# A change to a kernel

A Trainium2 kernel in raw Bass. Each change is traced through the code before it is run; then its result is given, and at the end why.

## The inputs

From the reference program:

~~~python
kernel_name = 'mk_lm_tower_d1_tok_ids512_r4_9efc51'
~~~

The reference program's inputs, by name, type and shape:

~~~text
x: int32 [32, 128]
itok_BS_0_21: int32 [32, 128]
L0_tok_W_embed: float32 [22, 128]
L0_tok_W_proj: float32 [128, 128]
L0_tok_b_proj: float32 [128]
L0_tok_W_gap: float32 [256]
L0_tok_b_gap: float32 [1]
L0_attn_Wq: float32 [8, 16]
L0_attn_Wk: float32 [8, 16]
L0_attn_Wv: float32 [8, 16, 16]
L0_attn_Wm: float32 [128, 128]
L0_ffn_Wg: float32 [128, 8]
L0_ffn_W: float32 [8, 128, 512]
L0_ffn_V: float32 [8, 128, 512]
L0_ffn_W2: float32 [8, 512, 128]
~~~

## The kernel

This version passes the check below. Parts that the changes do not touch are left out, as marked.

~~~python
import concourse.bass as bass
from concourse import mybir
from contextlib import ExitStack
def tower(nc, tok_x, tok_y, we_t, w_proj, b_proj, w_gap, b_gap, iota66, wqk_pl, wv_bd, w_m, w_g, w_up, v_up, w_down,
          eye, below, head_mask, row_consts, rank8, region0, out):
    f32 = mybir.dt.float32
    i32 = mybir.dt.int32
    ALU = mybir.AluOpType
    ACT = mybir.ActivationFunctionType
    AX = mybir.AxisListType
    NB, T, E = 32, 128, 128
    NV = we_t.shape[1]
    H = T // 2
    ROWS = 26
# ... lines 15 to 23 left out
    X0 = 2.0 ** -60
    LN2 = 0.6931471805599453
    LNX0 = 60.0 * LN2
# ... lines 27 to 29 left out
    with ctx:
        def sb(name, shape, dt=f32):
            return ctx.enter_context(nc.sbuf_tensor(name, shape, dt))
# ... lines 33 to 36 left out
        th_dram = nc.dram_tensor("th_dram", (2, NB, T, T), f32).ap()
        g_dram = nc.dram_tensor("g_dram", (2, NB, T, T), f32).ap()
        x_dram = nc.dram_tensor("x_dram", (2, NB, T, T), f32).ap()
        REG = NB * T + 128
        NX, F = 8, 512
        FC = F // 128
        NH, HD = 8, 16
        NQ = NB // 4
        TILES = 2 * NB * T // 128 + NX - 1
# ... lines 46 to 52 stand in the diff
        xd_dram = nc.dram_tensor("xd_dram", (NX * REG + 128, ROW), f32).ap()
        y_dram = nc.dram_tensor("y_dram", (2 * NB * T, E), f32).ap()
        fr, bf16 = mybir.dt.float32r, mybir.dt.bfloat16
        V3 = 3 * NV
        wet_sb = sb("wet_sb", [E, NV])
        wproj_sb = sb("wproj_sb", [E, E])
        bproj_sb = sb("bproj_sb", [E, 1])
        wgap_sb = sb("wgap_sb", [E, 2])
# ... lines 61 to 63 left out
        nvt = sb("nvt", [128, NB])
        zdiag = sb("zdiag", [128, NB])
        ones_f = sb("ones_f", [128, 128])
        thf = sb("thf", [T, NB, T])
        h1 = thf
        wqk_sb = sb("wqk_sb", [E, 32])
        wm_sb = sb("wm_sb", [E, E])
        wg_sb = sb("wg_sb", [E, NX])
        eye_sb = sb("eye_sb", [128, 128])
        below_sb = sb("below_sb", [128, 128], bf16)
        ones_sb = sb("ones_sb", [128, 128], bf16)
        mask_sb = sb("mask_sb", [128, NH])
# ... lines 76 to 83 stand in the diff
        ps = pb("ps", [128, 8, 512])
        align = ExitStack()
        def al(name, shape, dt=f32):
            return align.enter_context(nc.sbuf_tensor(name, shape, dt))
        D = al("D", [128, 6 * H + 2 * RT * (H + 1) + (STEPS + RING + 3 * ROWS) * H])
        at, parts = 0, []
        for shape in ((2, 2, H), (2, H), (RT, H + 1), (RT, H + 1), (STEPS, H), (RING, H), (ROWS, 3, H)):
# ... lines 91 to 93 left out
            part = D[:, at:at + size]
            at += size
# ... lines 96 to 98 left out
        free = D[:, at - (RING + 3 * ROWS) * H:at]
        tokx = TH[0:V3, SKEW:SKEW + NB * T // H, :].rearrange("p a c -> p (a c)").bitcast(i32)
        toky = free[0:NV, 0:NB * T].bitcast(i32)
        gy = free[0:V3, 0:NB * T // 2].bitcast(bf16)
        ohx, ohy = (free[0:n, NB * T * k // 2:NB * T * (k + 1) // 2].bitcast(bf16) for k, n in ((2, V3), (3, NV)))
        ye = al("ye", [128, H + 2], i32)
        te = al("te", [128, H + 2])
        yz = al("yz", [128, 1], i32)
        tz = al("tz", [128, 1])
        xz = al("xz", [128, 1])
        lz = al("lz", [128, 1])
        mz = al("mz", [128, 1])
# ... lines 111 to 117 stand in the diff
        gpart = al("gpart", [NV, 3, NV], bf16)
        gleft = al("gleft", [NV, 2, NV])
        uv = al("uv", [NV, 2])
        cnt = al("cnt", [NV, 2, 4, NB])
        thr = al("thr", [T, NB, T])
# ... lines 123 to 125 left out
        wdn = sb("wdn", [128, NX, FC, E])
# ... lines 127 to 131 left out
        h0q = [sb(f"h0q{k}", [T, 4, T]) for k in range(2)]
        gb = sb("gb", [T, 4, T])
        xf = sb("xf", [T, 4, T])
        xb = sb("xb", [T, 4, T])
        stage = [sb(f"stage{k}", [128, F]) for k in range(2)]
        x1 = [sb(f"x1{k}", [T, 4, T]) for k in range(2)]
# ... lines 138 to 150 left out
        pay = [sb(f"pay{k}", [128, 4, 2, ROW]) for k in range(2)]
        st6 = sb("st6", [128, 4, 6])
        mv = sb("mv", [128, 2, 4, 2])
        r1 = sb("r1", [128, 2, 2, 4])
# ... lines 155 to 171 stand in the diff
        tilesf = sb("tilesf", [128, TILES])
        tilf = sb("tilf", [128, 2, TILES])
        past = sb("past", [128, TILES, NX])
        ones8 = sb("ones8", [128, NX])
        xrow = [stage[k // 2][:, ROW * (k % 2):ROW * (k % 2) + ROW] for k in range(4)]
# ... lines 177 to 182 left out
        dest = sb("dest", [128, 4], i32)
# ... lines 184 to 229 left out
        s_rkc = sem("s_rkc")
        s_xcl = sem("s_xcl")
        s_const = sem("s_const")
        s_consts = sem("s_consts")
        s_ldq = [sem(f"s_ldq{q}") for q in range(NQ)]
        s_half = sem("s_half")
        s_h0 = sem("s_h0")
        s_ldx = [sem(f"s_ldx{q}") for q in range(NQ)]
# ... lines 238 to 242 left out
        s_hx = sem("s_hx")
# ... lines 244 to 267 left out
        s_ex = sem("s_ex")
        s_msk = sem("s_msk")
        s_rkp = sem("s_rkp")
        s_slot = sem("s_slot")
        s_pay = sem("s_pay")
        s_pad0 = sem("s_pad0")
        s_table = sem("s_table")
        s_counts = sem("s_counts")
        s_padw = sem("s_padw")
# ... lines 277 to 288 left out
        s_yl = [sem(f"s_yl{q}") for q in range(NQ)]
# ... lines 290 to 292 left out
        def need(eng, s, n):
            if n > 0:
                eng.wait_ge(s, n)
# ... lines 296 to 333 left out
        STEPS_OF_ATTENTION = range(-18, START + UNROLLED)
        def pair(piece, n, ahead):
            if 0 <= n + ahead < NB:
                piece(n + ahead)
# ... lines 338 to 343 stand in the diff
            return n // 2
        def at_tile(k):
            return slice(k, k + 1) if isinstance(k, int) else bass.ds(k, 1)
# ... lines 347 to 351 left out
        def _(sp):
            sp.dma_start(toky[:], tok_y.partition_broadcast(NV)).then_inc(s_tok, 16)
            sp.dma_start(tokx[:], tok_x.partition_broadcast(V3)).then_inc(s_tokx, 16)
            sp.wait_ge(s_thf, NQ)
            sp.wait_ge(s_thr, NQ)
# ... lines 357 to 369 left out
            def store_rows(c, first, end):
                for h in range(2):
# ... lines 372 to 375 left out
                    at = slot_of(c, lo - c * ROWS + 1)
                    for d in range(2):
# ... lines 378 to 380 left out
                        sp.dma_start(lane_rows(x_dram, d, h, lo, hi),
                                     X[lanes, at:at + hi - lo, 1:H + 1]).then_inc(s_lst[c], 16)
# ... lines 383 to 391 left out
            def load_gauge(q):
# ... lines 393 to 395 left out
                sp.dma_start(h0q[q % 2][:], g_dram[0, b].rearrange("b i j -> i b j")).then_inc(s_ldq[q], 16)
                sp.dma_start(gb[:], g_dram[1, b].rearrange("b i j -> i b j")).then_inc(s_ldq[q], 16)
            def load_linear(q):
                need(sp, s_h0, q)
                b = slice(4 * q, 4 * q + 4)
                sp.dma_start(xf[:], x_dram[0, b].rearrange("b i j -> i b j")).then_inc(s_ldx[q], 16)
                sp.dma_start(xb[:], x_dram[1, b].rearrange("b i j -> i b j")).then_inc(s_ldx[q], 16)
            def load_weights(c):
                kind, e = c // NX, c % NX
                need(sp, s_whi, c - 1)
                need(sp, s_wlo, c - 1)
# ... lines 407 to 409 left out
            for n in STEPS_OF_ATTENTION:
                quad(load_linear, n, 14)
                quad(load_gauge, n, 17)
                if 0 <= n + 3 < CHUNKS:
                    load_weights(n + 3)
                if CHUNKS <= n < CHUNKS + NX:
                    load_down(n - CHUNKS)
            sp.wait_ge(s_pad0, 2)
# ... lines 418 to 428 stand in the diff
                sp.wait_ge(s_table, tables)
            def load(k, c):
                row = sp.value_load(tili[0:1, 0, bass.ds(k, 1)] if not isinstance(k, int) else tili[0:1, 0, k:k + 1],
                                    min_val=0, max_val=NX * REG)
                if not (isinstance(k, int) and k < 4):
                    sp.wait_ge(s_xcp, k - 3)
                    sp.wait_ge(s_dest, k - 3)
# ... lines 436 to 447 stand in the diff
            for k in range(ROUNDS_END, TILES):
                load(k, k % 4)
            for c in range(4):
                sp.wait_ge(s_ys[c], 16 * len(range(c, TILES, 4)))
            for q in range(NQ):
                b = slice(4 * q, 4 * q + 4)
# ... lines 454 to 456 left out
            for q in range(NQ):
                b = slice(4 * q, 4 * q + 4)
                sp.wait_ge(s_fin, 2 * q + 2)
                sp.dma_start(out[b].rearrange("b i j -> i b j"), h1[:, b, :]).then_inc(s_out, 16)
            sp.wait_ge(s_out, 16 * NQ)
        @block.tensor
        def _(pe):
# ... lines 464 to 497 left out
            nc.tensor.matmul(ps[:, 0, 0:NB], ones_f[64:96, :], zdiag[64:96, :], start=True, stop=True).then_inc(s_zp, 1)
# ... lines 499 to 546 left out
            def turn_heads(q):
                pe.wait_ge(s_on, 4 * q + 4)
                pe.wait_ge(s_xnt, min(q + 4, NQ))
# ... lines 550 to 560 left out
            def turn_inputs(q):
                pe.wait_ge(s_x3, q + 1)
                pe.wait_ge(s_ont, min(q + 2, NQ))
                need(pe, s_rkc, q)
                for k in range(4):
                    m = nc.tensor.transpose(ps[:, 0, T * k:T * k + T], pay[q % 2][:, k, 0, 0:E], eye_sb[:])
                m.then_inc(s_x3tp, 1)
            def gate_logits(q):
                pe.wait_ge(s_x3t, q + 1)
                pe.wait_ge(s_qk, min(q + 5, NQ))
                need(pe, s_msk, q)
                for k in range(4):
                    m = nc.tensor.matmul(ps[:, 2, 256 + NX * k:256 + NX * k + NX], x3t[:, T * k:T * k + T], wg_sb[:],
                                         start=True, stop=True)
                m.then_inc(s_lgp, 1)
# ... lines 576 to 585 stand in the diff
                    pe.wait_ge(s_xc, k)
                    pe.wait_ge(s_xcl, k)
                nc.tensor.transpose(ps[:, 6, 0:T], xrow[c][:, 0:E], eye_sb[:]).then_inc(s_xcp, 1)
            def up(k, c, e):
                pe.wait_ge(s_xc, k + 1)
                pe.wait_ge(s_xcl, k + 1)
                for n, hi, lo, free in ((3, wup_hi, wup_lo, s_silu), (4, vup_hi, vup_lo, s_hid)):
                    if not (isinstance(k, int) and k < 1):
                        pe.wait_ge(free, k)
                    m = three(ps[:, n, :], (xcol_hi[c % 2], xcol_lo[c % 2]),
                              [w[:, bass.ds(e, 1), :].rearrange("p e f -> p (e f)") for w in (hi, lo)])
                    m.then_inc(s_up, 1)
            def turn(k, c):
                pe.wait_ge(s_hid, k + 1)
                if not (isinstance(k, int) and k < 1):
                    pe.wait_ge(s_ht, k)
                for n in range(FC):
                    m = nc.tensor.transpose(ps[:, 5, T * n:T * n + T], hid[c % 2][:, T * n:T * n + T],
                                            eye_sb[:])
                m.then_inc(s_htp, 1)
            def down(k, c, e):
                pe.wait_ge(s_ht, k + 1)
                if not (isinstance(k, int) and k < 1):
                    pe.wait_ge(s_y, k)
                for n in range(FC):
                    m = nc.tensor.matmul(ps[:, 7, 0:E], hidt[c % 2][:, T * n:T * n + T],
                                         wdn[:, bass.ds(e, 1), n, :].rearrange("p e n -> p (e n)"),
                                         start=(n == 0), stop=(n == FC - 1))
                m.then_inc(s_dn, 1)
            def experts_begin():
# ... lines 616 to 619 left out
                pe.wait_ge(s_sq, NB)
                pe.wait_ge(s_mn, NB)
                pe.wait_ge(s_on, NB)
            expert = {}
            def expert_of(k):
                return pe.value_load(tili[0:1, 1, at_tile(k)], min_val=0, max_val=NX - 1)
            def pe_tiles(first, count):
                places = range(count)
                expert = {0: expert_of(first)}
                for n in places:
# ... lines 630 to 634 left out
                    if n < 2 and (not isinstance(k, int) or k >= 2):
                        expert[n - 2] = expert_of(k - 2)
                    if not isinstance(k, int) or 1 <= k < TILES + 1:
                        turn(k - 1, (c + 3) % 4)
                    if n + 1 < count and (not isinstance(k, int) or k + 1 < TILES):
                        expert[n + 1] = expert_of(k + 1)
                    if not isinstance(k, int) or k >= 2:
                        down(k - 2, (c + 2) % 4, expert[n - 2])
            pe.wait_ge(s_const, 16 * 10)
            pe.wait_ge(s_consts, 5)
            pe.wait_ge(s_wraw, 1)
            for n in STEPS_OF_ATTENTION:
# ... lines 647 to 652 stand in the diff
                quad(ranks, n, -14)
                quad(project, n, 6)
                quad(turn_inputs, n, -11)
                quad(merge, n, -7)
# ... lines 657 to 671 stand in the diff
            pe_tiles(ROUNDS_END, TILES - ROUNDS_END + 2)
        @block.scalar
        def _(act):
# ... lines 675 to 677 left out
            for dst, src in ((wqk_sb[:], wqk_pl), (raw_v[:], wv_bd), (raw_m[:], w_m),
                             (wg_sb[:], w_g), (eye_sb[:], eye), (raw_below[:], below), (mask_sb[:], head_mask),
                             (rowc_sb[:], row_consts), (rank8_sb[:], rank8), (region_sb[:], region0)):
                act.dma_start(dst, src).then_inc(s_const, 16)
            nc.scalar.preload_act_table_set("natural_log_exp_and_others")
            for q in range(8):
                act.wait_ge(s_gyp, q + 1)
                nc.scalar.activation(gy[:, 512 * q:512 * q + 512], ps[0:V3, q, :], ACT.Copy, scale=-1.0).then_inc(s_gy, 1)
# ... lines 686 to 692 left out
            nc.scalar.activation(wm_sb[:], ps[:, 1, 0:E], ACT.Copy).then_inc(s_wraw, 1)
            act.wait_ge(s_gap, 1)
            act.wait_ge(s_init, 3)
            def coefficients(i, k):
                s = i * ROWS + k
                act.wait_ge(s_diff, 2 * s + 1)
                nc.scalar.activation(weights_of(i * ROWS + k)[:, 0, :], C3[:, k, 0, :], ACT.Exp, bias=n2a[:, 0:1]).then_inc(s_coef, 1)
                act.wait_ge(s_diff, 2 * s + 2)
                nc.scalar.activation(weights_of(i * ROWS + k)[:, 1:3, :], C3[:, k, 1:3, :], ACT.Exp).then_inc(s_coef, 1)
# ... lines 702 to 717 left out
            for i in range(BLKS):
                if i > 0:
                    act.wait_ge(s_ren, 4 * i)
                    first = slot_of(i, 0)
                    edge(beside(M[64:128, first + SKEW, 0:1], X[64:128, first + SKEW, 0:1]),
                         beside(M[0:64, first, H:H + 1], X[0:64, first, H:H + 1]))
# ... lines 724 to 728 left out
            nc.scalar.activation(lz[64:96, :], xz[64:96, :], ACT.Ln, scale=2.0 ** 60).then_inc(s_zl, 1)
            def root(k, c, n):
                act.wait_ge(s_var, k)
                nc.scalar.activation(lnv[:, c, 0:n, :], var[:, c, 0:n, :], ACT.Ln).then_inc(s_lnv, 1)
                act.wait_ge(s_lnv, k)
                nc.scalar.activation(r1[:, c, 0:n, :], lnv[:, c, 0:n, :], ACT.Exp, scale=-0.5).then_inc(s_root, 1)
# ... lines 735 to 746 stand in the diff
                need(act, s_qkp, q - 1)
                nc.scalar.activation(xnt[q % 2][:], ps[:, 0, :], ACT.Copy).then_inc(s_xnt, 1)
            def values(q):
                need(act, s_o, 4 * q - 4)
# ... lines 751 to 753 left out
            def qk_high(q):
                act.wait_ge(s_qkp, q + 1)
                need(act, s_qk, q)
# ... lines 757 to 774 left out
            def heads_high(q):
                act.wait_ge(s_ontp, q + 1)
                need(act, s_rp, q)
                nc.scalar.activation(ont[:], ps[:, 0, :], ACT.Copy).then_inc(s_ont, 1)
            def copy_inputs(q):
                act.wait_ge(s_x3, q + 1)
                need(act, s_sent, q - 1)
                nc.scalar.activation(pay[q % 2][:, :, 1, 0:E], pay[q % 2][:, :, 0, 0:E], ACT.Copy).then_inc(s_x3c, 1)
            def inputs(q):
                act.wait_ge(s_x3tp, q + 1)
                need(act, s_lgp, q)
# ... lines 786 to 792 stand in the diff
                nc.scalar.activation(hi, staged, ACT.Copy).then_inc(s_whi, 1)
            def columns(k, c):
                act.wait_ge(s_xcp, k + 1)
# ... lines 796 to 815 left out
            for n in STEPS_OF_ATTENTION:
                quad(heads_high, n, -6)
                quad(tokens_high, n, 7)
                quad(inputs, n, -12)
                pair(exponentials, n, 1)
                quad(posterior, n, 12)
                quad(root_first, n, 10)
                quad(qk_high, n, 5)
                quad(values, n, 2)
                pair(square, n, 2)
# ... lines 826 to 832 stand in the diff
                    columns(0, 0)
                k = n - START
                if 0 <= k < UNROLLED:
                    act_tile(k, k % 4, head=True)
            with act.Fori(UNROLLED, ROUNDS_END, 4) as t:
                for c in range(4):
                    act_tile(t + c, c)
            for k in range(ROUNDS_END, TILES + 1):
                act_tile(k, k % 4, tail=max(0, k - TILES + 2))
        @block.gpsimd
        def _(pool):
            pool.memset(padt[:], 0.0).then_inc(s_pad0, 1)
            pool.wait_ge(s_pad0, 1)
# ... lines 846 to 852 stand in the diff
            pool.memset(ones_f[:], 1.0).then_inc(s_init, 1)
            pool.wait_ge(s_init, 1)
            pool.memset(M[0:64, 0, 1:H + 1], NEG)
# ... lines 856 to 861 left out
            for i in range(BLKS):
                for k in range(ROWS):
                    s, at = i * ROWS + k, slot_of(i, k)
                    n = N[:, s % RING, :]
                    pool.wait_ge(s_add, i * ADDS + k + 1)
                    pool.tensor_tensor(C3[:, k, 0:2, :], shifted(M, at, 1, 2),
                                       bass.AP(tensor=n.tensor, offset=n.offset,
                                               ap=[n.ap[0], [H, 1], [0, 2], [1, H]]),
                                       ALU.subtract).then_inc(s_diff, 1)
# ... lines 871 to 876 stand in the diff
                pool.wait_ge(s_slot, q + 1)
                pool.wait_ge(s_x3c, q + 1)
                pool.wait_ge(s_pay, q + 1)
                for k in pairs:
                    for j in range(2):
                        pool.indirect_dma_start(xd_dram, bass.IndirectOffsetOnAxis(slot[:, q, j, k:k + 1], 0),
                                                pay[q % 2][:, k, j, :], None).then_inc(s_sc[2 * k + j], 16)
# ... lines 884 to 887 left out
            def sent(q):
# ... lines 889 to 892 left out
                pool.engine_nop().then_inc(s_sent, 1)
            def scatter(k, c):
# ... lines 895 to 897 left out
                pool.indirect_dma_start(y_dram, bass.IndirectOffsetOnAxis(dest[:, c:c + 1], 0), yrow[c], None,
                                        bounds_check=2 * NB * T - 1, oob_is_err=False).then_inc(s_ys[c], 16)
# ... lines 900 to 914 left out
        def _(dve):
            chain = [0]
            def link(ins):
                chain[0] += 1
                ins.then_inc(s_dv, 1)
                dve.wait_ge(s_dv, chain[0])
            V_ = nc.vector
            dve.wait_ge(s_small, 1)
            V_.tensor_scalar(zt[:], ps[:, 0, 0:NV], bproj_sb[:, 0:1], None, ALU.add).then_inc(s_smallv, 1)
# ... lines 924 to 950 left out
            V_.tensor_scalar(n2a[:], ps[:, 0, 0:1], -2.0 / T, bgap2[:, 0:1], ALU.mult, ALU.add).then_inc(s_gap, 1)
            dve.wait_ge(s_consts, 2)
            V_.tensor_copy(tokf[:], tokid[:])
            V_.tensor_copy(run[:, 0, :], region_sb[:]).then_inc(s_consts, 1)
            dve.wait_ge(s_gap, 1)
            dve.wait_ge(s_init, 3)
            dve.wait_ge(s_consts, 3)
            def row(t, s):
                return cells(t, s, 1, H + 1)
            for i in range(BLKS):
                def best_from_above(k):
                    at = slot_of(i, k)
# ... lines 963 to 965 left out
                    nc.vector.scalar_tensor_tensor(above(k), cells(M, at, 0, H), n2a[:, 0:1], row(M, at),
                                                   ALU.add, ALU.max).then_inc(s_above, 1)
                def weigh(k):
                    at = slot_of(i, k)
# ... lines 970 to 975 left out
                    nc.vector.tensor_tensor(U[:, k % 2], x, weights_of(i * ROWS + k)[:, 0:2, :], ALU.mult).then_inc(s_weigh, 1)
                def best_of_row(k):
                    s, at = i * ROWS + k, slot_of(i, k + 1)
# ... lines 979 to 983 left out
                    nc.vector.tensor_tensor_scan(row(M, at), above(k), TH[:, s, :], cells(M, at, 0, 1),
                                                 ALU.max, ALU.subtract).then_inc(s_row, 1)
                def sums(of_n, of_v):
# ... lines 987 to 995 left out
                    if of_v is None:
                        nc.vector.tensor_tensor(n, m, th, ALU.add).then_inc(s_add, 1)
                    elif of_n is None:
                        nc.vector.tensor_tensor(v, u, w, ALU.add).then_inc(s_add, 1)
                    else:
                        nc.vector.tensor_tensor(beside(v, n), beside(u, m), beside(w, th), ALU.add).then_inc(s_add, 1)
                def sum_of_row(k):
                    at = slot_of(i, k + 1)
# ... lines 1004 to 1006 left out
                    nc.vector.tensor_tensor_scan(row(X, at), weights_of(i * ROWS + k)[:, 2, :], V[:, k % 2, :], cells(X, at, 0, 1),
                                                 ALU.mult, ALU.add).then_inc(s_lin, 1)
# ... lines 1009 to 1019 left out
                if i < BLKS - 1:
# ... lines 1021 to 1028 left out
                    nc.vector.tensor_scalar(te[:], ye[:], -float(X0_BITS), LN2 / ONE, ALU.add, ALU.mult).then_inc(s_ren, 1)
# ... lines 1030 to 1032 left out
                    nc.vector.tensor_tensor(from_row(M, 2), from_row(M, 0), te[:], ALU.add).then_inc(s_ren, 1)
# ... lines 1034 to 1041 left out
            link(V_.tensor_scalar(tz[ends, :], yz[ends, :], -float(X0_BITS), LN2 / ONE, ALU.add, ALU.mult))
            link(V_.scalar_tensor_tensor(mz[ends, :], tz[ends, :], n2a[ends, 0:1], M[ends, z, H:H + 1], ALU.add, ALU.add))
            dve.wait_ge(s_zl, 1)
            total = lz[ends, 0:1]
            V_.scalar_tensor_tensor(zdiag[ends, :],
                                    bass.AP(tensor=total.tensor, offset=total.offset, ap=[total.ap[0], [0, NB]]),
                                    mz[ends, 0:1], eye_sb[ends, ends], ALU.add, ALU.mult).then_inc(s_zd, 1)
            def over(a, n):
                return bass.AP(tensor=a.tensor, offset=a.offset, ap=[a.ap[0], a.ap[1], [0, n]])
# ... lines 1051 to 1057 stand in the diff
                for k in range(4):
                    m = V_.scalar_tensor_tensor(h[:, k, :], h[:, k, :], nvt[:, 4 * q + k:4 * q + k + 1],
                                                gb[:, k, ::-1], ALU.add, ALU.add)
                m.then_inc(s_e2, 1)
# ... lines 1062 to 1072 stand in the diff
                link(m)
                for k in range(4):
                    m = V_.bn_aggr(mv[:, c, k, :], st6[:, k, :])
                link(m)
                m = V_.tensor_scalar(var[:, c, 0, :], mv[:, c, :, 1], EPS, None, ALU.add)
                if c == 0:
                    link(m)
                    m = V_.scalar_tensor_tensor(var[:, 0, 1, :], var[:, 0, 0, :], EPS, mv[:, 0, :, 1], ALU.mult, ALU.add)
                m.then_inc(s_var, 1)
            rounds = [0]
            def inverse_roots(c, n):
# ... lines 1084 to 1110 stand in the diff
                link(V_.scalar_tensor_tensor(qk_x[:], qk_hi[:].bitcast(f32), rowc_sb[:, 0:1], ps[:, 2, 0:T],
                                             ALU.mult, ALU.add))
                V_.tensor_scalar(qs[q % 2][:], qk_x[:], rowc_sb[:, 1:2], rowc_sb[:, 2:3], ALU.mult, ALU.add)
                link(V_.tensor_scalar(qk_k[:], qk_x[:], rowc_sb[:, 3:4], rowc_sb[:, 4:5], ALU.mult, ALU.add))
                V_.tensor_tensor(kx[q % 2][:].rearrange("p (h s) -> p h s", s=T), each(qk_k[:], NH),
                                 over(mask_sb[:], T), ALU.mult).then_inc(s_qk, 1)
            def nearest(n):
                dve.wait_ge(s_d, n + 1)
                need(dve, s_p, n - 2)
                link(V_.tensor_reduce(rc[:, 0, :], ps[:, 3:5, :].rearrange("p a (h s) -> p (a h) s", s=T),
                                      AX.X, ALU.min, apply_absolute_value=True))
                V_.scalar_tensor_tensor(mn[:, n % 3, :], rc[:, 0, :], 1.0 / HD ** 0.5, rc[:, 0, :],
                                        ALU.mult, ALU.mult).then_inc(s_mn, 1)
# ... lines 1124 to 1128 left out
            def normalise(n):
                q, k = n // 4, n % 4
                dve.wait_ge(s_o, n + 1)
                need(dve, s_ontp, q - 1)
                o = ps[:, 7, 0:NH * (HD + 1)].rearrange("p (h d) -> p h d", d=HD + 1)
                link(V_.reciprocal(rc[:, 1, :], o[:, :, HD]))
                V_.tensor_tensor(on[q % 2][:, k, :].rearrange("p (h d) -> p h d", d=HD), o[:, :, 0:HD],
                                 over(rc[:, 1, :], HD), ALU.mult).then_inc(s_on, 1)
            def residual(q):
                dve.wait_ge(s_rp, q + 1)
# ... lines 1139 to 1144 stand in the diff
                inverse_roots(1, 1)
                need(dve, s_sent, q - 1)
                for k in range(4):
                    m = V_.tensor_scalar(pay[q % 2][:, k, 0, 0:E], h1[:, 4 * q + k, :], mv[:, 1, k, 0:1], r1[:, 1, 0, k:k + 1],
                                         ALU.subtract, ALU.mult)
                m.then_inc(s_x3, 1)
            def pick(src, k):
                link(V_.tensor_reduce(top[:, k, :], src, AX.X, ALU.max))
                link(V_.tensor_tensor(eq[:], src, over(top[:, k, :], NX), ALU.is_equal))
# ... lines 1154 to 1228 stand in the diff
                                 ALU.mult, ALU.min).then_inc(s_table, 1)
            def hidden(k, c):
                dve.wait_ge(s_silu, k + 1)
                dve.wait_ge(s_up, 2 * k + 2)
                if not (isinstance(k, int) and k < 2):
                    dve.wait_ge(s_htp, k - 1)
                V_.tensor_tensor(hid[c % 2], act_up[c % 2], ps[:, 4, :], ALU.mult).then_inc(s_hid, 1)
            def destination(k, c):
# ... lines 1237 to 1240 left out
                V_.tensor_copy(dest[:, c:c + 1], xrow[c][:, E:E + 1]).then_inc(s_dest, 1)
            def column_low(k, c):
# ... lines 1243 to 1245 left out
                V_.tensor_tensor(xcol_lo[c % 2], ps[:, 6, 0:T], xcol_hi[c % 2].bitcast(f32),
                                 ALU.subtract).then_inc(s_xcl, 1)
            def gated(k, c):
# ... lines 1249 to 1251 left out
                V_.tensor_scalar(yrow[c], ps[:, 7, 0:E], rowgate[:, c:c + 1], None, ALU.mult).then_inc(s_y, 1)
# ... lines 1253 to 1260 left out
                    gated(k - 2, (c + 2) % 4)
            for n in STEPS_OF_ATTENTION:
                quad(read_ranks, n, -15)
# ... lines 1264 to 1284 stand in the diff
                if 0 <= k < UNROLLED:
                    dve_tile(k, k % 4, head=True)
            with dve.Fori(UNROLLED, ROUNDS_END, 4) as t:
                for c in range(4):
                    dve_tile(t + c, c)
            for k in range(ROUNDS_END, TILES + 2):
                dve_tile(k, k % 4, tail=max(0, k - TILES + 2))
            for q in range(NQ):
                b = slice(4 * q, 4 * q + 4)
                dve.wait_ge(s_yl[q], 32)
                V_.tensor_tensor(h1[:, b, :], h1[:, b, :], ya[q], ALU.add).then_inc(s_fin, 1)
                dve.wait_ge(s_fin, 2 * q + 1)
                V_.tensor_tensor(h1[:, b, :], h1[:, b, :], yb[q], ALU.add).then_inc(s_fin, 1)
def kernel(**inputs):
# ... lines 1299 to 1315 left out
    NH, HD = wq.shape
# ... lines 1317 to 1320 left out
        for part in range(2):
# ... lines 1322 to 1326 left out
    part = p % 32 // NH
# ... lines 1328 to 1348 left out
~~~

## The check

Each version is built for the chip and then run in the instruction-level simulator with its race detector on. The run must end, and the outputs must be finite and agree with the reference within bounds. A version can fail by a data race, a semaphore race, a deadlock, NaN or inf, wrong values, a read of memory that it has not written, or a refusal by the build. The simulator fills memory that was never written with NaN and refuses most reads of bytes that still belong to an earlier tile. The race detector takes semaphore waits and drains, with what follows from them, as order. Queue order serves between TensorE's matmuls and transposes, except in the row-tile case below; on another engine it does not order a compute instruction's write after an earlier compute instruction's read, whatever the distance. It also counts as data races, when nothing orders them, two engines on one PSUM bank and 32-partition quadrant, reads included; two matmuls from different row tiles of one tiling mode into one bank and quadrant; and two Pool instructions in which different Q7 cores both read or both write the same 16 partitions, the cores being counted from each operand's start partition. A wait on an engine's compute instruction covers its earlier compute instructions. Most reads of SBUF or PSUM bytes last written under another tensor's name are refused, padding included.

## Change 1, to the kernel above

~~~diff
--- before.py
+++ after.py
@@ -46,7 +46,7 @@
         HALF = NB // 2
         EARLY = 2 * HALF * T // 128 - NX + 1
         START, UNROLLED = NB + 1, 28
-        TABLE_AT, PADS_AT = HALF + 13, 19
+        TABLE_AT, PADS_AT = HALF + 13, 16
         ROUNDS_END = UNROLLED + (TILES - UNROLLED) // 8 * 8
         ROW = E + 2
         EPS = 1e-5
@@ -76,8 +76,8 @@
         rowc_sb = sb("rowc_sb", [128, 5])
         rank8_sb = sb("rank8_sb", [128, NX])
         region_sb = sb("region_sb", [128, NX])
-        run = sb("run", [128, NB + 1, NX])
-        tokf = sb("tokf", [128, 2, NB])
+        run = sb("run", [128, NQ + 1, NX])
+        tokf = sb("tokf", [128, NB, 2])
         padt = sb("padt", [128, ROW])
         tili = sb("tili", [128, 4, TILES + 8], i32)
         tl = sb("tl", [128, 6, NX])
@@ -111,7 +111,7 @@
         raw_v = al("raw_v", [E, E])
         raw_m = al("raw_m", [E, E])
         raw_below = al("raw_below", [128, 128])
-        tokid = al("tokid", [128, 2, NB], i32)
+        tokid = al("tokid", [128, NB, 2], i32)
         bgap2 = al("bgap2", [128, 1])
         zt = al("zt", [E, NV])
         gm = al("gm", [NV, NV])
@@ -155,17 +155,16 @@
         var = sb("var", [128, 2, 2, 4])
         lnv = sb("lnv", [128, 2, 2, 4])
         nwt = sb("nwt", [128, 2, 4])
+        hs = sb("hs", [128, 2, 4])
         mn = sb("mn", [128, 3, NH])
         rc = sb("rc", [128, 2, NH])
-        lg = sb("lg", [128, 4, NX])
         lg2 = sb("lg2", [128, 4, NX])
         eq = sb("eq", [128, 4, NX])
         ohk = sb("ohk", [128, 2, 4, NX])
-        msk = sb("msk", [128, 4, NX], bf16)
+        msk = sb("msk", [128, 5, NX], bf16)
         top = sb("top", [128, 2, 4])
         first = sb("first", [128, 4])
         gate = sb("gate", [128, 2, 4])
-        ranks = sb("ranks", [128, 2 * 4 * NX])
         rank = sb("rank", [128, 4, NX])
         slotf = sb("slotf", [128, 2, 4])
         slot = sb("slot", [128, NQ, 2, 4], i32)
@@ -338,6 +337,13 @@
         def quad(piece, n, ahead):
             if (n + ahead) % 4 == 0 and 0 <= n + ahead < NB:
                 piece((n + ahead) // 4)
+        def late(piece, n, ahead, by):
+            q = (n + ahead) // 4
+            if (n + ahead) % 4 == 0 and 0 <= q < NQ // 2:
+                piece(q)
+            q = (n + ahead - by) // 4
+            if (n + ahead - by) % 4 == 0 and NQ // 2 <= q < NQ:
+                piece(q)
         def pta(n):
             return n + (n + 1) // 2
         def ptd(n):
@@ -418,11 +424,10 @@
             sp.dma_start(xd_dram[NX * REG:NX * REG + 128, :], padt[:]).then_inc(s_padw, 16)
             sp.wait_ge(s_whi, CHUNKS)
             sp.wait_ge(s_wlo, CHUNKS)
-            def pads():
+            def pad(e):
                 sp.wait_ge(s_counts, 1)
-                for e in range(NX):
-                    row = sp.value_load(tili[0:1, 2, e:e + 1], min_val=0, max_val=NX * REG)
-                    sp.dma_start(xd_dram[bass.ds(row, 128), :], padt[:]).then_inc(s_padw, 16)
+                row = sp.value_load(tili[0:1, 2, e:e + 1], min_val=0, max_val=NX * REG)
+                sp.dma_start(xd_dram[bass.ds(row, 128), :], padt[:]).then_inc(s_padw, 16)
             def rows_sent(quads, tables):
                 for k in range(8):
                     sp.wait_ge(s_sc[k], 16 * quads)
@@ -436,12 +441,12 @@
                 sp.dma_start(xrow[c], xd_dram[bass.ds(row, 128), :]).then_inc(s_xr[c], 16)
             rows_sent(HALF // 4, 1)
             for k in range(UNROLLED):
-                if k == PADS_AT:
-                    pads()
                 if k == EARLY:
                     rows_sent(NQ, 2)
                     sp.wait_ge(s_padw, 16 * (NX + 1))
                 load(k, k % 4)
+                if 0 <= k - PADS_AT < NX:
+                    pad(k - PADS_AT)
             with sp.Fori(UNROLLED, ROUNDS_END, 4) as t:
                 for c in range(4):
                     load(t + c, c)
@@ -576,10 +581,14 @@
             def ranks(q):
                 pe.wait_ge(s_msk, q + 1)
                 pe.wait_ge(s_ont, min(q + 3, NQ))
-                nc.tensor.matmul(ps[:, 0, 0:32], below_sb[:], msk[:, :, :].rearrange("p b e -> p (b e)"),
-                                 start=True, stop=True)
-                nc.tensor.matmul(ps[:, 0, 32:64], ones_sb[:], msk[:, :, :].rearrange("p b e -> p (b e)"),
-                                 start=True, stop=True).then_inc(s_rkp, 1)
+                nc.tensor.matmul(ps[:, 0, 0:NX * 5], below_sb[:], msk[:, :, :].rearrange("p b e -> p (b e)"),
+                                 start=True, stop=False)
+                for j in range(4):
+                    of_batch = msk[:, j, :]
+                    m = nc.tensor.matmul(ps[:, 0, NX * (j + 1):NX * 5], ones_sb[:],
+                                         bass.AP(tensor=of_batch.tensor, offset=of_batch.offset,
+                                                 ap=[of_batch.ap[0], [0, 4 - j], of_batch.ap[1]]), start=False, stop=(j == 3))
+                m.then_inc(s_rkp, 1)
             def column(k, c):
                 pe.wait_ge(s_xr[c], round_of(k, c))
                 if not (isinstance(k, int) and k < 1):
@@ -647,6 +656,11 @@
                 pair(distances, n, 2)
                 if 0 <= n <= NB:
                     turn_and_attend(n)
+                k = n - START
+                if k >= 0:
+                    expert[k] = expert_of(k)
+                    up(k, k % 4, expert[k])
+                    column(k + 1, (k + 1) % 4)
                 quad(turn_tokens, n, 8)
                 quad(gate_logits, n, -12)
                 quad(turn_heads, n, -5)
@@ -657,15 +671,10 @@
                 if n == START - 1:
                     experts_begin()
                     column(0, 0)
-                k = n - START
-                if 0 <= k < UNROLLED:
-                    expert[k] = expert_of(k)
-                    up(k, k % 4, expert[k])
-                    column(k + 1, (k + 1) % 4)
-                    if k >= 1:
-                        turn(k - 1, (k + 3) % 4)
-                    if k >= 2:
-                        down(k - 2, (k + 2) % 4, expert.pop(k - 2))
+                if k >= 1:
+                    turn(k - 1, (k + 3) % 4)
+                if k >= 2:
+                    down(k - 2, (k + 2) % 4, expert.pop(k - 2))
             pe.wait_ge(s_table, 2)
             with pe.Fori(UNROLLED, ROUNDS_END, 8) as t:
                 pe_tiles(t, 8)
@@ -735,12 +744,14 @@
             rounds = [0]
             def posterior(q):
                 act.wait_ge(s_e2, q + 1)
-                nc.scalar.activation(h0q[q % 2][:], h0q[q % 2][:], ACT.Exp, scale=0.5).then_inc(s_half, 1)
+                nc.scalar.activation(h0q[q % 2][:], h0q[q % 2][:], ACT.Exp).then_inc(s_half, 1)
             def root_first(q):
                 rounds[0] += 1
                 root(rounds[0], 0, 2)
             def root_second(q):
                 rounds[0] += 1
+                if 4 * q + 9 >= START:
+                    nc.scalar.preload_act_table_set("natural_log_exp_and_others")
                 root(rounds[0], 1, 1)
             def tokens_high(q):
                 act.wait_ge(s_xntp, q + 1)
@@ -786,7 +797,10 @@
                 nc.scalar.activation(x3t[:], ps[:, 0, :], ACT.Copy).then_inc(s_x3t, 1)
             def gates(q):
                 act.wait_ge(s_df, q + 1)
-                nc.scalar.activation(gate[:, 1, :], gate[:, 0, :], ACT.Exp).then_inc(s_ex, 1)
+                if q < NQ - 3:
+                    nc.scalar.activation(gate[:, 1, :], gate[:, 0, :], ACT.Exp).then_inc(s_ex, 1)
+                else:
+                    nc.scalar.activation(gate[:, 1, :], gate[:, 0, :], ACT.Tanh, scale=0.5).then_inc(s_ex, 1)
             def weights_high(c):
                 hi, _, staged = parts_of(c)
                 act.wait_ge(s_stage[c % 2], 16 * (c // 2 + 1))
@@ -826,7 +840,7 @@
                 pair(turned, n, 0)
                 quad(root_second, n, -9)
                 quad(copy_inputs, n, -11)
-                quad(gates, n, -14)
+                late(gates, n, -14, -1)
                 if 0 <= n + 1 < CHUNKS:
                     weights_high(n + 1)
                 if n == START - 1:
@@ -846,7 +860,7 @@
             pool.memset(padt[:, E:E + 1], float(2 * NB * T)).then_inc(s_pad0, 1)
             pool.iota(tili[:, 3, 0:TILES], [[1, TILES]], base=0, channel_multiplier=0)
             pool.memset(ones_sb[:], 1.0).then_inc(s_consts, 1)
-            pool.iota(tokid[:], [[NB * T, 2], [T, NB]], base=0, channel_multiplier=1).then_inc(s_consts, 1)
+            pool.iota(tokid[:], [[T, NB], [NB * T, 2]], base=0, channel_multiplier=1).then_inc(s_consts, 1)
             pool.memset(M[:, :, 0:1], NEG)
             pool.memset(X[:, :, 0:1], X0)
             pool.memset(X[:, 0, 1:H + 1], X0)
@@ -871,6 +885,7 @@
                     pool.tensor_tensor(C3[:, k, 2, :], M[:, at + 1, 0:H], n, ALU.subtract).then_inc(s_diff, 1)
             for c in range(BLKS):
                 pool.wait_ge(s_lst[c], stored[c])
+            pool.memset(msk[:, 4, :], 0.0)
             for r in range(2):
                 pool.memset(va[r][:, :, :, HD:HD + 1], 1.0).then_inc(s_consts, 1)
             def send(q, pairs):
@@ -1051,7 +1066,7 @@
             def each(a, n):
                 return bass.AP(tensor=a.tensor, offset=a.offset, ap=[a.ap[0], [0, n], a.ap[1]])
             dve.wait_ge(s_zp, 1)
-            link(V_.tensor_scalar(nvt[:], ps[:, 0, 0:NB], -1.0, 2.0 * LNX0, ALU.mult, ALU.add))
+            link(V_.tensor_scalar(nvt[:], ps[:, 0, 0:NB], -1.0, LNX0, ALU.mult, ALU.add))
             def log_posterior(q):
                 h = h0q[q % 2]
                 dve.wait_ge(s_ldq[q], 32)
@@ -1062,11 +1077,9 @@
             def posterior(q):
                 h = h0q[q % 2]
                 dve.wait_ge(s_ldx[q], 32)
+                link(V_.scalar_tensor_tensor(xf[:], xf[:], 1.0 / X0, xb[:, :, ::-1], ALU.mult, ALU.mult))
                 dve.wait_ge(s_half, q + 1)
-                link(V_.tensor_tensor(xf[:], xf[:], h[:], ALU.mult))
-                link(V_.tensor_tensor(xf[:], xf[:], xb[:, :, ::-1], ALU.mult))
-                link(V_.tensor_tensor(h[:], xf[:], h[:], ALU.mult))
-                dve.engine_nop().then_inc(s_h0, 1)
+                V_.tensor_tensor(h[:], xf[:], h[:], ALU.mult).then_inc(s_h0, 1)
             def moments(c, src):
                 for k in range(4):
                     m = V_.bn_stats(st6[:, k, :], src(k))
@@ -1084,27 +1097,27 @@
                 y, r, t = var[:, c, 0:n, :], r1[:, c, 0:n, :], nwt[:, 0:n, :]
                 rounds[0] += 1
                 dve.wait_ge(s_root, rounds[0])
-                link(V_.tensor_tensor(t, r, r, ALU.mult))
+                link(V_.scalar_tensor_tensor(t, r, -0.5, r, ALU.mult, ALU.mult))
                 link(V_.tensor_tensor(t, t, y, ALU.mult))
-                link(V_.tensor_scalar(t, t, -0.5, 1.5, ALU.mult, ALU.add))
-                link(V_.tensor_tensor(r, r, t, ALU.mult))
+                link(V_.scalar_tensor_tensor(r, t, 1.5, r, ALU.add, ALU.mult))
             def first_moments(q):
                 dve.wait_ge(s_h0, q + 1)
                 moments(0, lambda k: h0q[q % 2][:, k, :])
             def first_norms(q):
                 h = h0q[q % 2]
                 inverse_roots(0, 2)
-                for k in range(4):
-                    m = V_.tensor_scalar(x1[q % 2][:, k, :], h[:, k, :], mv[:, 0, k, 0:1], r1[:, 0, 0, k:k + 1],
-                                         ALU.subtract, ALU.mult)
-                link(m)
+                V_.tensor_scalar(hs[:, 0, :], r1[:, 0, 0, :], 1.0, None, ALU.add)
+                link(V_.scalar_tensor_tensor(hs[:, 1, :], mv[:, 0, :, 0], -1.0, r1[:, 0, 0, :], ALU.mult, ALU.mult))
                 need(dve, s_va, q - 1)
                 need(dve, s_xntp, q - 1)
                 for k in range(4):
                     m = V_.tensor_scalar(xn[q % 2][:, k, :], h[:, k, :], mv[:, 0, k, 0:1], r1[:, 0, 1, k:k + 1],
                                          ALU.subtract, ALU.mult)
                 m.then_inc(s_xn, 1)
-                V_.tensor_tensor(h1[:, 4 * q:4 * q + 4, :], h[:], x1[q % 2][:], ALU.add).then_inc(s_hx, 1)
+                for k in range(4):
+                    m = V_.tensor_scalar(h1[:, 4 * q + k, :], h[:, k, :], hs[:, 0, k:k + 1], hs[:, 1, k:k + 1],
+                                         ALU.mult, ALU.add)
+                m.then_inc(s_hx, 1)
             def queries_keys(q):
                 dve.wait_ge(s_qkh, q + 1)
                 need(dve, s_d, 4 * q - 4)
@@ -1139,6 +1152,7 @@
                 b = slice(4 * q, 4 * q + 4)
                 V_.tensor_tensor(h1[:, b, :], h1[:, b, :], ps[:, 1, :].rearrange("p (b j) -> p b j", j=T),
                                  ALU.add).then_inc(s_h1, 1)
+            def second_moments(q):
                 dve.wait_ge(s_h1, q + 1)
                 moments(1, lambda k: h1[:, 4 * q + k, :])
             def second_norms(q):
@@ -1154,75 +1168,88 @@
                 link(V_.tensor_tensor(eq[:], eq[:], each(rank8_sb[:], 4), ALU.mult))
                 link(V_.tensor_reduce(first[:], eq[:], AX.X, ALU.max))
                 link(V_.tensor_tensor(ohk[:, k], each(rank8_sb[:], 4), over(first[:], NX), ALU.is_equal))
-            def choose(q):
+            def logits():
+                return ps[:, 2, 256:288].rearrange("p (b e) -> p b e", e=NX)
+            def choose_first(q):
                 dve.wait_ge(s_lgp, q + 1)
-                link(V_.tensor_copy(lg[:], ps[:, 2, 256:288].rearrange("p (b e) -> p b e", e=NX)))
-                pick(lg[:], 0)
-                link(V_.scalar_tensor_tensor(lg2[:], ohk[:, 0], -1e30, lg[:], ALU.mult, ALU.add))
+                pick(logits(), 0)
+            def choose_second(q):
+                link(V_.scalar_tensor_tensor(lg2[:], ohk[:, 0], -1e30, logits(), ALU.mult, ALU.add))
                 pick(lg2[:], 1)
-                V_.tensor_tensor(msk[:], ohk[:, 0], ohk[:, 1], ALU.add).then_inc(s_msk, 1)
+                V_.tensor_tensor(msk[:, 0:4, :], ohk[:, 0], ohk[:, 1], ALU.add).then_inc(s_msk, 1)
                 V_.tensor_tensor(gate[:, 0, :], top[:, 1, :], top[:, 0, :], ALU.subtract).then_inc(s_df, 1)
             def read_ranks(q):
                 dve.wait_ge(s_rkp, q + 1)
-                V_.tensor_copy(ranks[:], ps[:, 0, 0:64]).then_inc(s_rkc, 1)
+                need(dve, s_rkc, q)
+                V_.tensor_tensor(rank[:], ps[:, 0, 0:4 * NX].rearrange("p (b e) -> p b e", e=NX), each(run[:, q, :], 4), ALU.add)
+                V_.tensor_tensor(run[:, q + 1, :], ps[:, 0, 4 * NX:5 * NX], run[:, q, :], ALU.add).then_inc(s_rkc, 1)
             def places(q):
                 dve.wait_ge(s_rkc, q + 1)
-                for k in range(4):
-                    link(V_.tensor_tensor(run[:, 4 * q + k + 1, :], run[:, 4 * q + k, :],
-                                          ranks[:, 32 + NX * k:40 + NX * k], ALU.add))
-                link(V_.tensor_tensor(rank[:], run[:, 4 * q:4 * q + 4, :],
-                                      ranks[:, 0:32].rearrange("p (b e) -> p b e", e=NX), ALU.add))
-                V_.tensor_tensor(ohk[:, 0], ohk[:, 0], rank[:], ALU.mult)
-                link(V_.tensor_tensor(ohk[:, 1], ohk[:, 1], rank[:], ALU.mult))
+                both = ohk[:, :, :, :].rearrange("p j b e -> p j (b e)")
+                link(V_.tensor_tensor(both, both, each(rank[:].rearrange("p b e -> p (b e)"), 2), ALU.mult))
                 link(V_.tensor_reduce(slotf[:], ohk[:], AX.X, ALU.add))
                 V_.tensor_copy(slot[:, q], slotf[:]).then_inc(s_slot, 1)
+            def gate_weights(q):
+                V_.tensor_copy(pay[q % 2][:, :, :, E:E + 1].rearrange("p b j o -> p b (j o)"), tokf[:, 4 * q:4 * q + 4, :])
+                weights = [pay[q % 2][:, :, j, E + 1:ROW].rearrange("p b o -> p (b o)") for j in range(2)]
                 dve.wait_ge(s_ex, q + 1)
-                link(V_.tensor_scalar(gate[:, 0, :], gate[:, 1, :], 1.0, None, ALU.add))
-                link(V_.reciprocal(top[:, 0, :], gate[:, 0, :]))
-                link(V_.tensor_tensor(top[:, 1, :], top[:, 0, :], gate[:, 1, :], ALU.mult))
-                for j in range(2):
-                    V_.tensor_copy(pay[q % 2][:, :, j, E:E + 1].rearrange("p b o -> p (b o)"), tokf[:, j, 4 * q:4 * q + 4])
-                    m = V_.tensor_copy(pay[q % 2][:, :, j, E + 1:ROW].rearrange("p b o -> p (b o)"), top[:, j, :])
-                m.then_inc(s_pay, 1)
+                if q < NQ - 3:
+                    link(V_.tensor_scalar(gate[:, 0, :], gate[:, 1, :], 1.0, None, ALU.add))
+                    link(V_.reciprocal(weights[0], gate[:, 0, :]))
+                    V_.tensor_tensor(weights[1], weights[0], gate[:, 1, :], ALU.mult).then_inc(s_pay, 1)
+                else:
+                    V_.tensor_scalar(weights[0], gate[:, 1, :], -0.5, 0.5, ALU.mult, ALU.add)
+                    V_.tensor_scalar(weights[1], gate[:, 1, :], 0.5, 0.5, ALU.mult, ALU.add).then_inc(s_pay, 1)
             def weights_low(c):
                 hi, lo, staged = parts_of(c)
                 dve.wait_ge(s_whi, c + 1)
                 V_.tensor_tensor(lo, staged, hi.bitcast(f32), ALU.subtract).then_inc(s_wlo, 1)
             counts, tiles, ends, jump, done, starts = (tl[:, k, :] for k in range(6))
-            def list_tiles(first, count, gap):
+            def tile_experts(first, count):
                 at = slice(0, count)
                 link(V_.tensor_tensor_scan(ends, ones8[:], tiles, 0.0, ALU.mult, ALU.add))
                 link(V_.tensor_tensor(past[:, at, :], over(tilesf[:, at], NX), each(ends, count), ALU.is_ge))
                 link(V_.tensor_reduce(tilf[:, 0, at], past[:, at, 0:NX - 1], AX.X, ALU.add))
+                V_.tensor_copy(tili[:, 1, first:first + count], tilf[:, 0, at])
+            def tile_jumps(gap, count):
+                at = slice(0, count)
                 link(V_.tensor_tensor(past[:, at, :], past[:, at, :], each(gap, count), ALU.mult))
                 link(V_.tensor_reduce(tilf[:, 1, at], past[:, at, :], AX.X, ALU.add))
-                V_.tensor_copy(tili[:, 1, first:first + count], tilf[:, 0, at])
-            def early_tiles():
-                link(V_.memset(ones8[:], 1.0))
-                link(V_.tensor_copy(tilesf[:], tili[:, 3, 0:TILES]))
-                link(V_.tensor_tensor(counts, run[:, HALF, :], region_sb[:], ALU.subtract))
+            def early_counts():
+                V_.memset(ones8[:], 1.0)
+                V_.tensor_copy(tilesf[:], tili[:, 3, 0:TILES])
+                dve.wait_ge(s_rkc, NQ // 2)
+                link(V_.tensor_tensor(counts, run[:, NQ // 2, :], region_sb[:], ALU.subtract))
                 link(V_.tensor_copy(tili[:, 2, NX:2 * NX], counts))
                 link(V_.tensor_single_scalar(tili[:, 2, 2 * NX:3 * NX], tili[:, 2, NX:2 * NX], 7, ALU.arith_shift_right))
                 link(V_.tensor_copy(tiles, tili[:, 2, 2 * NX:3 * NX]))
                 link(V_.tensor_scalar(jump, tiles, -1.0, float(REG // 128), ALU.mult, ALU.add))
-                list_tiles(0, EARLY, jump)
+            def early_tiles():
+                tile_experts(0, EARLY)
+                tile_jumps(jump, EARLY)
                 at = slice(0, EARLY)
                 link(V_.tensor_tensor(tilf[:, 1, at], tilf[:, 1, at], tilesf[:, at], ALU.add))
                 V_.tensor_scalar(tili[:, 0, at], tilf[:, 1, at], 128.0, None, ALU.mult).then_inc(s_table, 1)
+            def early_done():
                 link(V_.tensor_tensor(starts, ends, tiles, ALU.subtract))
                 link(V_.tensor_scalar(starts, starts, -1.0, float(EARLY), ALU.mult, ALU.add))
                 link(V_.scalar_tensor_tensor(done, starts, 0.0, tiles, ALU.max, ALU.min))
-            def other_tiles():
-                V_.tensor_copy(tili[:, 2, 0:NX], run[:, NB, :]).then_inc(s_counts, 1)
-                link(V_.tensor_tensor(counts, run[:, NB, :], region_sb[:], ALU.subtract))
+            def all_counts():
+                dve.wait_ge(s_rkc, NQ)
+                V_.tensor_copy(tili[:, 2, 0:NX], run[:, NQ, :]).then_inc(s_counts, 1)
+                link(V_.tensor_tensor(counts, run[:, NQ, :], region_sb[:], ALU.subtract))
                 link(V_.tensor_scalar(tili[:, 2, NX:2 * NX], counts, 127.0, None, ALU.add))
                 link(V_.tensor_single_scalar(tili[:, 2, 2 * NX:3 * NX], tili[:, 2, NX:2 * NX], 7, ALU.arith_shift_right))
+            def other_counts():
                 link(V_.tensor_copy(tiles, tili[:, 2, 2 * NX:3 * NX]))
                 link(V_.tensor_tensor(tiles, tiles, done, ALU.subtract))
                 link(V_.tensor_scalar(jump, tiles, -1.0, float(REG // 128), ALU.mult, ALU.add))
                 link(V_.tensor_tensor(jump, jump, done, ALU.subtract))
                 link(V_.tensor_tensor(jump[:, 0:NX - 1], jump[:, 0:NX - 1], done[:, 1:NX], ALU.add))
-                list_tiles(EARLY, TILES - EARLY, jump)
+            def other_tiles():
+                tile_experts(EARLY, TILES - EARLY)
+            def other_rows():
+                tile_jumps(jump, TILES - EARLY)
                 at = slice(0, TILES - EARLY)
                 link(V_.scalar_tensor_tensor(tilf[:, 1, at], tilf[:, 1, at], done[:, 0:1], tilesf[:, at], ALU.add, ALU.add))
                 V_.tensor_scalar(tili[:, 0, EARLY:TILES], tilf[:, 1, at], 128.0, float(NX * REG),
@@ -1264,21 +1291,24 @@
                 pair(nearest, n, 2)
                 quad(queries_keys, n, 4)
                 quad(residual, n, -8)
+                late(second_moments, n, -8, -1)
                 quad(posterior, n, 11)
                 quad(first_moments, n, 11)
                 pair(turned, n, 0)
                 quad(second_norms, n, -10)
                 quad(first_norms, n, 9)
                 pair(normalise, n, -1)
-                quad(choose, n, -13)
+                quad(choose_first, n, -13)
+                late(choose_second, n, -13, -1)
                 quad(places, n, -15)
+                late(gate_weights, n, -15, -1)
                 quad(log_posterior, n, 13)
                 if 0 <= n < CHUNKS:
                     weights_low(n)
-                if n == TABLE_AT:
-                    early_tiles()
-                if n == NB + 12:
-                    other_tiles()
+                for at, part in ((TABLE_AT, early_counts), (TABLE_AT, early_tiles), (TABLE_AT + 2, early_done),
+                                 (NB + 12, all_counts), (NB + 13, other_counts), (NB + 14, other_tiles), (NB + 15, other_rows)):
+                    if n == at:
+                        part()
                 if n == START - 1:
                     column_low(0, 0)
                 k = n - START
~~~

### Trace

1. The hunks, in order.
   - PADS_AT goes 19 → 16.
   - `run` becomes [128, NQ+1, NX]; `tokf` and `tokid` become [128, NB, 2].
   - `hs` is new, `lg` and `ranks` are gone, and `msk` gains a fifth block.
   - A helper `late(piece, n, ahead, by)` is new.
   - SP: `pads` becomes `pad(e)`, one per tile after `load`.
   - PE: `ranks(q)` writes ps bank 0 columns 0:40 with five matmuls. `up`/`column` move ahead in the loop body.
   - ACT: posterior Exp has no scale, there is a table preload in `root_second`, Tanh gates for q ≥ 5, and `late(gates, n, -14, -1)`.
   - Pool: the iota pattern is swapped, and there is a memset of `msk[:, 4, :]`.
   - DVE: `nvt` constant, `posterior`, Newton step, `first_norms` through `hs`. `residual` is split into `residual` and `second_moments`, `choose` and `places` are split, and the table work is cut in pieces. `second_moments`, `choose_second` and `gate_weights` are called through `late`.

2. Ranks on PE. The first matmul covers NX*5 = 40 columns with start=True. Then j = 0 writes 8:40 (32 columns, moving operand 4×8), j = 1 writes 16:40 (24, 3×8), j = 2 writes 24:40 (16, 2×8), and j = 3 writes 32:40 (8, 1×8). Widths agree. The first matmul set the bits of all 40 columns, so the others accumulate, as the Trainium skill's PSUM page states for matmuls without `first_mm`. Block b holds the ranks inside b plus the totals of earlier blocks, and block 4 holds the totals of all four. Bank 0 holds a single group here. The arithmetic closes.

3. Who writes `msk[:, 4, :]` before PE reads it? Pool's memset is followed on Pool by two va memsets with s_consts. The increments are 1 (ones_sb), 1 (tokid), 1 (DVE run copy), 2 (va) = 5, and `pe.wait_ge(s_consts, 5)` covers the memset. Whether msk shares bytes with an alignment buffer still in use depends on left-out sizes.

4. `read_ranks`. `rank` is PSUM 0:32 plus `run[:, q]` broadcast over 4. `run[:, q+1]` is PSUM 32:40 plus `run[:, q]`. `need(dve, s_rkc, q)` orders the read of `run[:, q]`. s_rkc rises on the second op, after both bank reads. `rank` was last read by the linked multiply in `places`. One PSUM input each. This closes.

5. Posterior scale. Before: exp(0.5·(a + 2·LNX0)) was applied twice, which is exp(a)·exp(2·LNX0). Now: exp(a + LNX0), times 1/X0 = exp(LNX0). The products are equal. The second op waits on the linked first and on s_half, then increments s_h0 itself. Closed.

6. `first_norms`. hs0 = r + 1 and hs1 = −mean·r, so h·hs0 + hs1 = h + (h − mean)·r. The hs0 write is unlinked, but the linked op after it covers it. The Newton form (t·y·(−0.5) + 1.5)·r is the same formula. Closed.

7. The token layout. iota gives p + T·b + NB·T·j in [b, j] order, and `tokf[:, 4q:4q+4, :]` has shape [128, 4, 2], matching pay's (b, j). Closed.

8. `pad(e)`: k = 16..23 on SP issues eight pads after the first at start, so s_padw reaches 16·9. The wait stands at k == EARLY with EARLY = 2·16·128/128 − 7 = 25. All pads are issued before k = 25. The count closes.

9. `late` by numbers, with NB = 32 and NQ = 8. For q < 4 it fires when n + ahead = 4q. For q ≥ 4 it fires when n + ahead − by = 4q. With by = −1 that is n + ahead + 1 = 4q, so n = 4q − ahead − 1, which is one step before the `quad` position. Is the producer placed early enough for that?
   - residual, ahead −8: n = 4q + 8, so q = 0 → 8, 3 → 20, 4 → 24, 7 → 36.
   - second_moments: q = 0 → 8 (after residual in the same body), q = 3 → 20, q = 4 → 16 + 7 = 23, q = 7 → 35.
   
   So second_moments(4) is issued in body n = 23 and residual(4) in body n = 24, on the same DVE queue.

10. What does second_moments(4) wait for? Its first line is `dve.wait_ge(s_h1, q + 1)`, so s_h1 ≥ 5. The printed increment is the end of residual: `ALU.add).then_inc(s_h1, 1)`, one per call. By n = 23 residual has run for q = 0..3, which leaves s_h1 = 4. The fifth increment comes from residual(4), behind the wait in DVE's own program. DVE executes its waits in program order, so it never gets there. Could the `quad` of residual fall at n = 23? (23 − 8) % 4 = 3, so no. No other printed line increments s_h1.

11. Does anything block or fail earlier? For q < 4, `late` equals `quad`, and the pieces stand in the right order: residual then second_moments, choose_first then choose_second, places then gate_weights. second_norms(3) is at n = 22, which is fine. The direct PSUM reads of the logits in bank 2 finish before the s_msk increment. PE's next gate_logits waits on s_msk, while `project`'s guard is left out, so a bank conflict there is only possible. The earliest late call with q ≥ 4 is second_moments(4) at n = 23.

12. The remaining late pieces, briefly. choose_second(4) would stand at n = 28 and choose_first(4) at n = 29, so it would use old `ohk` and logits. gate_weights(4) would be at n = 30, before places(4) at n = 31. gates(4) on ACT at n = 29 merely waits s_df. The first of these would give wrong values, but all lie beyond the stop in step 10.

13. Table pieces: early_counts at HALF+13 = 29 waits s_rkc ≥ 4. read_ranks(3) is at n = 27, satisfied. all_counts at n = 44 waits s_rkc ≥ 8, and read_ranks(7) is at n = 43, satisfied. No second cycle there.

14. Weighing: the self-wait of DVE on s_h1 at n = 23 holds on every schedule. PE, ACT, Pool and SP then starve behind it. The wrong selections of step 12 are never reached, and the unseen guards of bank 2 are only possible faults. The forecast is a hang.

Verdict before the run: it deadlocks (chance of passing: 3 in 100).

### Result

The version deadlocked.

~~~text
DeadlockException: Deadlock detected!
simulate(): machine quiescent with 14 timeline(s) still parked — deadlock:
  Core 0: DVE waits for an instruction of its own.
  The program has branches, so an instruction said to be still to come may never run.
  Core 0: DVE is stuck at I-10986 (BNStats, kernel.py:1085): s_h1 (Sem198) is 4 and must be >= 5. DVE I-11032 (TensorTensor, kernel.py:1153) would add 1, but comes 29 instructions after this wait, on the same engine; 3 more instructions would add to it.
  Core 0: SP is stuck at I-264 (EventSemaphore, just after kernel.py:424): s_sc0 (Sem2
~~~

## Trying a fix

Step 10 found it: `s_h1` 4, needed 5, is `second_moments(4)` waiting in `moments` for `residual(4)`, placed 29 instructions later on DVE. `late` subtracts `by` = -1, so all four late pieces come early. Adding `by` in the helper mends all four; SP's cut line follows.

~~~diff
--- before.py
+++ after.py
@@ -342,6 +342,6 @@
             if (n + ahead) % 4 == 0 and 0 <= q < NQ // 2:
                 piece(q)
-            q = (n + ahead - by) // 4
-            if (n + ahead - by) % 4 == 0 and NQ // 2 <= q < NQ:
+            q = (n + ahead + by) // 4
+            if (n + ahead + by) % 4 == 0 and NQ // 2 <= q < NQ:
                 piece(q)
         def pta(n):
~~~

For q = 4 the places become `residual` 24, `second_moments` 25, `second_norms` 26; `choose_first` 29, `choose_second` 30, `places` 31, `gate_weights` 32. `ranks` at 30 and `gates` at 31 wait on increments already placed, and the next `choose_first` is at 33. `project` ends at n = 22, so bank 2 should be free. Left-out guards and the memory under `msk` could still hide a second fault; the printed order makes a pass likely. Chance of passing: 88 in 100.

The patched version passed the check.

The pass confirms that with `+ by` no wait stands before its own engine's increment. It cures the fault and adds no wait. It keeps the split pieces and gives up nothing that the change set out to do; the version was not run on a chip. The one helper also places `gates`, `choose_second` and `gate_weights`, so no other printed place needs mending. No run tested the other hunks alone.

## Why change 1 failed

The code and the message together decide the rule: an engine cannot pass a wait whose increment stands behind it in its own stream. A chip would hang too (not run): the Trainium skill's "Debugging Trainium Hangs" lists an unsatisfiable semaphore wait as a cause. Before the change the same wait followed the add inside `residual` itself, so the increment always came first.

The trace in hindsight. The trace's forecast of a hang was right, and steps 9 and 10 decided it.

Step 12's second fault, `choose_second(4)` at n = 28 before `choose_first(4)` at n = 29, is gone in the patched version, where it falls at n = 30. `gate_weights(4)` moves from 30 to 32, after `places(4)` at 31, and `gates(4)` from 29 to 31. The wrong values forecast there were not seen in any run, since the hang came first.

The pass also settles, for the simulator only, the doubts left on unseen lines: the bytes of `msk` in step 3 and the bank 2 guard of `project` in step 11.

To carry over. When a helper shifts a piece of an unrolled software pipeline by a signed offset, put the real sign in and compute the trip of the consumer and of its producer for the first shifted index. A consumer that waits on its own engine's later increment never starts.
